# A change to a kernel

A Trainium2 kernel in raw Bass. Each change is traced through the code before it is run; then its result is given, and at the end why.

## The inputs

From the reference program:

~~~python
kernel_name = 'mk_macaron_d1_jaxref_r8_a52be8'
_drawn_inputs = setup_inputs
def setup_inputs(seed: int=0):
    np.random.seed(seed)
    _w = jnp.asarray
    def _L0_attn_setup():
        import jax, jax.numpy as jnp
        import numpy as np
        E = 256
        H = 3
        key = jax.random.key(seed)
        ks = jax.random.split(key, 6)
        B, N = (4, 256)
        x = jax.random.normal(ks[0], (B, N, E), dtype=jnp.float32)
        Wq = jax.random.normal(ks[1], (H, E, E), dtype=jnp.float32) * 0.02
        Wk = jax.random.normal(ks[2], (H, E, E), dtype=jnp.float32) * 0.02
        Wv = jax.random.normal(ks[3], (H, E, E), dtype=jnp.float32) * 0.02
        fc_w = jax.random.normal(ks[4], (E, E), dtype=jnp.float32) * 0.02
        fc_b = jax.random.normal(ks[5], (E,), dtype=jnp.float32) * 0.02
        return {'x': x, 'Wq': Wq, 'Wk': Wk, 'Wv': Wv, 'fc_w': fc_w, 'fc_b': fc_b}
    _L0_attn_in = _L0_attn_setup()
    def _L0_ffn_setup():
        import jax, jax.numpy as jnp
        import numpy as np
        B, S, H = (1, 128, 256)
        F = 128
        E = 16
        K = 2
        NS = 1
        ROUTE_SCALE = 1.0
        key = jax.random.key(seed)
        ks = jax.random.split(key, 8)
        def w(k, shape, fan_in):
            return jax.random.normal(k, shape, jnp.float32) * fan_in ** (-0.5)
        return {'hidden_states': jax.random.normal(ks[0], (B, S, H), jnp.float32), 'gate_w': w(ks[1], (H, E), H), 'expert_bias': jnp.zeros((E,), jnp.float32), 'shared_gate_w': w(ks[2], (H, F * NS), H), 'shared_up_w': w(ks[3], (H, F * NS), H), 'shared_down_w': w(ks[4], (F * NS, H), F * NS), 'experts_gate_up': w(ks[5], (E, H, 2 * F), H), 'experts_down': w(ks[6], (E, F, H), F)}
    _L0_ffn_in = _L0_ffn_setup()
    _d = {'L0_attn_x': _L0_attn_in['x'], 'L0_attn_Wq': _L0_attn_in['Wq'], 'L0_attn_Wk': _L0_attn_in['Wk'], 'L0_attn_Wv': _L0_attn_in['Wv'], 'L0_attn_fc_w': _L0_attn_in['fc_w'], 'L0_attn_fc_b': _L0_attn_in['fc_b'], 'L0_ffn_gate_w': _L0_ffn_in['gate_w'], 'L0_ffn_expert_bias': _L0_ffn_in['expert_bias'], 'L0_ffn_shared_gate_w': _L0_ffn_in['shared_gate_w'], 'L0_ffn_shared_up_w': _L0_ffn_in['shared_up_w'], 'L0_ffn_shared_down_w': _L0_ffn_in['shared_down_w'], 'L0_ffn_experts_gate_up': _L0_ffn_in['experts_gate_up'], 'L0_ffn_experts_down': _L0_ffn_in['experts_down']}
    _x0 = _d['L0_attn_x']
    _d['L0_attn_x'] = jax.random.normal(jax.random.fold_in(jax.random.key(seed), 1), (4, 512, 256), dtype=_x0.dtype)
    del _x0
    return _d
def setup_inputs(seed=0):
    import zlib
    import numpy as np
    out = dict(_drawn_inputs(seed))
    spreads = {'L0_ffn_expert_bias': (0.0, 0.1)}
    factors = {'L0_attn_Wq': 8.0,
     'L0_attn_Wk': 8.0,
     'L0_attn_Wv': 6.719,
     'L0_attn_fc_w': 7.094,
     'L0_attn_fc_b': 4.942}
    for name, (base, spread) in spreads.items():
        noise = np.random.default_rng([zlib.crc32(name.encode()), seed]).standard_normal(out[name].shape)
        drawn = base * np.exp(spread * noise) if base else spread * noise
        out[name] = jnp.asarray(drawn.astype(out[name].dtype))
    for name, factor in factors.items():
        out[name] = (out[name] * factor).astype(out[name].dtype)
    return out
~~~

## The kernel

This version passes the check below. Parts that the changes do not touch are left out, as marked.

~~~python
from contextlib import ExitStack
import numpy as np
import concourse.bass as bass
from concourse import mybir
F32 = mybir.dt.float32
F32R = mybir.dt.float32r
F16 = mybir.dt.float16
I32 = mybir.dt.int32
U32 = mybir.dt.uint32
ALU = mybir.AluOpType
ACT = mybir.ActivationFunctionType
AX = mybir.AxisListType.X
P = 128
BANK = 512
def tiles_per_word(experts):
    return 24 // (experts.bit_length() - 1)
# ... lines 17 to 19 left out
def macaron(nc, x_in, w_pack, wq, wk, wv, fc_t, fc_b, gate, bias, pack, out):
    B, N, H = x_in.shape
    T = B * N
    NT = T // P
    TB = N // P
    KH = H // P
    NW = w_pack.shape[0]
    E = NW - 1
# ... lines 28 to 41 left out
    SLOT_TILES = T * TOPK // P + E - 1
    EPS = 1e-5
    WCOLS = KH * 2 * F + H
    GU = 2 * F
    PER_LOAD = 4
    AT_LOADS = -(-SLOT_TILES // PER_LOAD)
    IN_SLAB = "a place in a slab: the expert is at most E - 1 and a rank at most the tokens routed so far"
    BOUNDED = "tile_expert is a count of is_le over E ends, held at E - 1 by a min"
    Q_SCALE = 1.0 / float(np.sqrt(H))
# ... lines 51 to 57 left out
    FOLD_PLACE = (0, 1, 0, 1, 0, 0)
    NI = SLOT_TILES
    LATE_T = (B - 1) * TB
    LATE_TILES = (LATE_T * TOPK + E - 1, TB * TOPK + E - 1)
    SPLIT_TILE = LATE_TILES[0]
    TILES = (NI, sum(LATE_TILES))
    BASE = (0, NI)
    DONE = (NI, NI + TILES[1])
    STEPS = tuple(n + LAG for n in TILES)
    SLAB_TILES = (LATE_T + 1, TB + 1)
    SLAB = sum(SLAB_TILES) * P
    SLAB_LATE = SLAB_TILES[0] * P
    TABLE = ((0, 40, 40), (80, 104, 24))
    LATE_PLACES = 8
    PAIRS_FROM = 44
    SLAB_NORM = {(2, 12 + 2 * i): i for i in range(TB)}
    SLAB_NORM.update({(3, 2 * i): TB + i for i in range(TB)})
    SLAB_NORM.update({(3, (13, 14, 16, 18)[i]): 2 * TB + i for i in range(TB)})
    SLAB_STORE = {(2, 14 + n): [(n // 2, n % 2)] for n in range(2 * TB)}
    SLAB_STORE.update({(3, 2 + n): [(TB + n // 2, n % 2)] for n in range(2 * TB)})
    SLAB_STORE.update({(3, 14 + n): [(2 * TB + n // 2, n % 2)] for n in range(2, 2 * TB)})
    SLAB_STORE[3, 15] = [(2 * TB, 0), (2 * TB, 1)]
# ... lines 80 to 86 stand in the diff
    EARLY_COMBINED = 9
    order = [E] + list(range(E))
    PAIR = 2 * P
    BATCH_PAIRS = N // PAIR
    FRONT_PAIRS = B * BATCH_PAIRS
    units = [(b, h, m) for b in range(B) for h in range(HEADS) for m in range(TB)]
    U = len(units)
    PER_BATCH = HEADS * TB
    folds = [(is_v, head) for is_v in (False, True) for head in range(HEADS)]
    pairs_of = [(t, k) for t in range(NT) for k in range(TOPK)]
    def row_value(n):
        return 16 * (n // ROWS + 1)
    y_out_value, y_stored = [], []
    total = [0] * Y_BUFS
    for r in range(2):
        for j in range(TILES[r]):
            total[j % Y_BUFS] += 16
            y_out_value.append(total[j % Y_BUFS])
            if r == 1 and j == SPLIT_TILE - 1:
                y_stored.append(list(total))
        y_stored.append(list(total))
# ... lines 108 to 117 left out
    def stage_turn(n):
        return sum(PLACE[i] == PLACE[n] for i in LOADED[:LOADED.index(n) + 1])
    x_rows = x_in.rearrange("b (t p) h -> (b t) p h", p=P)
    out_rows = out.rearrange("b (t p) h -> (b t) p h", p=P)
    xn_dram = nc.dram_tensor("xn_dram", (T, H), F32, kind="Internal").ap()
    y_dram = nc.dram_tensor("y_dram", (TILES[1] * P, H), F32, kind="Internal").ap()
    slab_dram = nc.dram_tensor("slab_dram", (E * SLAB, H), F32, kind="Internal").ap()
    pe, act, dve, pool, sp = nc.tensor, nc.scalar, nc.vector, nc.gpsimd, nc.sync
    with ExitStack() as ctx:
# ... lines 127 to 132 left out
        x_sb = sbuf("x_sb", [P, NT, H], F32)
        w_hi = sbuf("w_hi", [P, NW * WCOLS], F32R)
        w_lo = sbuf("w_lo", [P, NW * WCOLS], F32R)
        with nc.sbuf_tensor("late_pair", [P, LATE_PLACES, H], F32) as late_pair:
            pass
        with nc.sbuf_tensor("xn_all", [P, NT, H], F32) as xn_all, nc.sbuf_tensor("x_front", [P, 2, KH, N], F32R) as x_front:
            pass
        with (nc.sbuf_tensor("pick_lane", [P, len(pairs_of), P], F16) as pick_lane,
              nc.sbuf_tensor("pick_tile", [P, NT, TOPK, SLOT_TILES + 1], F16) as pick_tile):
            pass
        a_sp = sbuf("a_sp", [P, 2, HEADS, KH, H], F32R)
        b_sp = sbuf("b_sp", [P, 2, HEADS, KH, H], F32R)
        xT = sbuf("xT", [P, 2, 2, KH, N], F32R)
        g_sp = sbuf("g_sp", [P, 2, KH, N], F32R)
        with nc.sbuf_tensor("stage_more", [P, 2048], F32) as stage_more:
            pass
        with nc.sbuf_tensor("xt_late", [P, 3, 2, KH, P], F32R) as xt_late:
            pass
        e_sp = sbuf("e_sp", [P, 2, 2, N], F32R)
        v_sp = sbuf("v_sp", [P, 2, 2, H], F32R)
        stage = sbuf("stage", [P, 2 * WCOLS], F32)
        raw = sbuf("raw", [P, 2048], F32)
        route = sbuf("route", [P, 7, NT * E], F32)
        xn = sbuf("xn", [P, 2, H], F32)
        choice = sbuf("choice", [P, NT, E], F16)
        ident = sbuf("ident", [P, P], F32)
        before = sbuf("before", [P, P], F16)
# ... lines 160 to 166 left out
        token_no = sbuf("token_no", [P, NT], F32)
# ... lines 168 to 190 left out
        slab_to = sbuf("slab_to", [P, E], F32)
        zero_at = sbuf("zero_at", [P, E], I32)
        table = sbuf("table", [P, sum(t[2] for t in TABLE) * 2], I32)
        tile_of = sbuf("tile_of", [P, 4], F32)
        softmax_row = sbuf("softmax_row", [P, 3, 2, 1], F32)
        row_max, row_sum, row_inv = (softmax_row[:, i] for i in range(3))
        bank = [ctx.enter_context(nc.psum_tensor(f"bank{i}", [P, BANK], F32)) for i in range(8)]
        fcb_sb = route[:, 6, 0:H]
        stages = [buf[:, i * WCOLS:(i + 1) * WCOLS] for buf in (stage, raw, stage_more) for i in range(2)]
        fold_in = [route[:, 0:4, :].rearrange("p (m k) h -> p m k h", m=2),
                   stage_more[:, 0:1024].rearrange("p (m k h) -> p m k h", m=2, k=KH)]
        xn_late = [raw[:, at:at + H] for at in (2 * WCOLS, 2 * WCOLS + H)]
        pair_buf = stage[:].rearrange("p (i h) -> p i h", i=PAIRS)
        xt32 = [route[:, 4 + i, :].rearrange("p (k n) -> p k n", k=KH) for i in range(2)]
        front_x = [[x_front[:], xT[:, 1], xT[:, 0], g_sp[:]], [xT[:, 0], x_front[:], g_sp[:], xT[:, 1]]]
        shared_h = [xn[:].rearrange("p i h -> p (i h)"), raw[:, 2 * WCOLS:2 * WCOLS + N]]
        shared_hT = v_sp[:].rearrange("p i s h -> p (i s h)").rearrange("p (s n) -> p s n", s=2)
        late_hT = e_sp[:].rearrange("p a s n -> p (a s n)")[:, 0:2 * N].rearrange("p (s n) -> p s n", s=2)
        score_t = [route[0:E, 4:6, :].rearrange("p i n -> p (i n)"), xn[0:E].rearrange("p i h -> p (i h)")]
        first_xn = raw[:, 0:TB * H].rearrange("p (t h) -> p t h", t=TB)
# ... lines 211 to 216 stand in the diff
        here = lane_no16[:].bitcast(F32).rearrange("p (t e) -> p t e", t=TB)
        h_buf = raw[:, 1792:2048].rearrange("p (i f) -> p i f", i=2)
        ht_rows = e_sp[:].rearrange("p a s n -> p (a s n)")[:, 12 * P:16 * P].rearrange("p (i s n) -> p i s n", s=2, n=P)
        xt_rings = [xT[:, 1].rearrange("p s k n -> p (s k n)")[:, 0:6 * KH * P].rearrange(
            "p (i s k n) -> p i s k n", s=2, k=KH, n=P), xt_late[:]]
        e32 = raw[:, 0:2 * N].rearrange("p (i n) -> p i n", i=2)
        XT_BANKS, GU_BANKS, HT_BANK, Y_BANKS, FRONT_BANK, SIDE_BANK = (0, 1), (2, 3), 4, (5, 7), 6, 7
        S_BANKS, G_BANKS, V_BANK, O_BANKS = (0, 1), (2, 6), 3, (4, 5)
        FIRST_T_BANKS, FIRST_G_BANKS = (7, 0), (1, 7)
        logits_all = bank[SIDE_BANK][:, BANK - NT * E:]
        rank = bank[FRONT_BANK][:, 0:(NT + 1) * E].rearrange("p (t e) -> p t e", t=NT + 1)
        index = bank[FRONT_BANK][:, (NT + 1) * E:(NT + 1) * E + SLOT_TILES + 1]
        PACKED_AT = (NT + 1) * E + SLOT_TILES + 1
        packed = bank[FRONT_BANK][0:1, PACKED_AT:PACKED_AT + AT_LOADS * PER_LOAD]
        expert_at = top8_at[0:1].rearrange("p t k -> p (t k)").bitcast(I32)[:, 0:AT_LOADS * PER_LOAD]
        def tiles_by_expert(i, n=1):
            v = route[:, i:i + n, :].rearrange("p n (t e) -> p n t e", t=NT)
            return v[:, 0] if n == 1 else v
        score, biased, where = tiles_by_expert(0), tiles_by_expert(1), tiles_by_expert(6)
        work = tiles_by_expert(4, TOPK)
# ... lines 237 to 256 left out
        def o_tile(q):
            return bank[O_BANKS[q // 2]][:, (q % 2) * H:(q % 2 + 1) * H]
# ... lines 259 to 294 left out
        s_slab, s_slab_late, s_zero, s_zeros, s_zero_at = (sems("s_slab", TB), sem("s_slab_late"), sem("s_zero"),
                                                           sem("s_zeros"), sem("s_zero_at"))
# ... lines 297 to 328 left out
        def pe_program():
# ... lines 330 to 443 left out
            def shared_y(r, b):
# ... lines 445 to 450 left out
                at = E * WCOLS + KH * GU
                for q in range(TB):
                    if q % 2 == 0 and (b == 2 or r == 1 and b == 3):
                        pe.wait_ge(s_ssink, 2 * c - (1 if r == 0 else 3) + q // 2)
                    m = three_pass(bank[shared_y_banks(r, b)[q // 2]][:, q % 2 * H:(q % 2 + 1) * H],
                                   [[shared_turned(r, b)[:, part, q * P:(q + 1) * P] for part in range(2)]],
                                   [[w_hi[:, at:at + H], w_lo[:, at:at + H]]])
                    if q % 2 == 1:
                        m.then_inc(s_sy, 1)
            def rank_tokens(r, late):
# ... lines 461 to 466 left out
                for t in range(t0, t1):
                    m = pe.matmul(rank[:, t + 1:NT + 1, :], ones[:],
                                  choice[:, t, :].unsqueeze(1).to_broadcast([P, NT - t, E]), start=False,
                                  stop=(t == NT - 1), skip_group_check=True)
                m.then_inc(s_rank, 1)
            def rank_again(b):
# ... lines 473 to 482 left out
                for t in range(TB):
                    m = pe.matmul(dst[:, t + 1:TB + 1, :], ones[:],
                                  choice[:, t0 + t, :].unsqueeze(1).to_broadcast([P, TB - t, E]), start=False,
# ... lines 486 to 501 left out
            def index_tokens(r):
                chunks = len(pairs_of) // CHUNK
                pe.wait_ge(s_experts, r + 1)
                for c in range(chunks):
                    pe.wait_ge(s_lane, r * chunks + c + 1)
                    pe.wait_ge(s_token, r + 1)
                    for n in range(c * CHUNK, (c + 1) * CHUNK):
                        t, k = pairs_of[n]
                        m = pe.matmul(index, pick_lane[:, n, :], pick_tile[:, t, k, :], start=(n == 0),
                                      stop=(n == len(pairs_of) - 1), skip_group_check=True)
                m.then_inc(s_inv, 1)
            def fold(n):
                at = FOLD_PLACE[n]
                pe.wait_ge(s_raw[at], 32 * FOLD_PLACE[:n + 1].count(at))
# ... lines 516 to 519 left out
                for e in range(KH):
                    for k in range(KH):
                        m = pe.matmul(bank[FRONT_BANK][:, e * H:(e + 1) * H], fold_in[at][:, 0, k, e * P:(e + 1) * P],
                                      fold_in[at][:, 1, k, :], start=(k == 0), stop=(k == KH - 1))
# ... lines 524 to 535 left out
            def first_g(f, n):
                at = slice(n * PAIR, (n + 1) * PAIR)
# ... lines 538 to 543 left out
                rhs = [[xT[:, 0, part, k, at] for part in range(2)] for k in range(KH)]
                mm = three_pass(bank[FIRST_G_BANKS[f]][:, at], lhs, rhs)
# ... lines 546 to 559 left out
            def ffn(r, between):
# ... lines 561 to 563 left out
                def pick_weights(j):
# ... lines 565 to 568 left out
                    if i % PER_LOAD == 0:
                        at = TABLE[late][0] + i
                        _, expert["at"] = nc.values_load_multi_w_load_instructions(
                            (table if r == 1 else expert_at)[0:1, at:at + PER_LOAD], engines=[mybir.EngineType.PE],
                            min_val=0, max_val=(E - 1) * WCOLS, skip_runtime_bounds_check_because=BOUNDED)
                    at0 = expert["at"][i % PER_LOAD]
                    return lambda part, at, size: (w_hi, w_lo)[part][:, bass.ds(at0 + at, size)]
                for s in range(STEPS[r]):
# ... lines 577 to 614 left out
                    if d >= 0:
# ... lines 616 to 623 left out
                        three_pass(bank[Y_BANKS[d % 2]][:, 0:H], lhs,
                                   [[w(0, KH * GU, H), w(1, KH * GU, H)]]).then_inc(s_y, 1)
# ... lines 626 to 653 left out
            def attn_values(u, b, h, m):
# ... lines 655 to 662 left out
                three_pass(bank[V_BANK][:, 0:H], lhs, rhs).then_inc(s_v, 1)
# ... lines 664 to 776 left out
        def act_program():
# ... lines 778 to 848 left out
            def fold_split(n):
# ... lines 850 to 852 left out
                act.mul(dst[:, 0, head], bank[FRONT_BANK][:, 0:KH * H].rearrange("p (k h) -> p k h", k=KH),
# ... lines 854 to 867 left out
                        act.wait_ge(s_attn_t, t - TB + 1)
                        if b >= 2 and q == 1:
                            act.wait_ge(s_v, PER_BATCH * (b - 1))
                            act.wait_ge(s_s, PER_BATCH * (b - 1))
                        elif b == 1 and q == 1:
                            act.wait_ge(s_gu, NI)
                        act.copy(xT[:, b % 2, 0, :, (q - 1) * P:q * P],
                                 bank[SIDE_BANK][:, 0:KH * P].rearrange("p (k n) -> p k n", k=KH)).then_inc(
                                     s_attn_hi, 1)
                    yield
            def ffn(r, between):
                base, NI = BASE[r], TILES[r]
                xt_ring = xt_rings[r]
                for s in range(STEPS[r]):
                    d, g, v = s - LAG, s - 1, s - H_LAG
                    if 0 <= v < NI:
                        act.wait_ge(s_hT, base + v + 1)
                        if v >= 2:
                            act.wait_ge(s_y, base + v - 1)
                        elif r == 1:
                            act.wait_ge(s_o, U)
# ... lines 889 to 894 stand in the diff
                            act.wait_ge(s_o, U if s == 2 else U - 1)
                        act.copy(xt_ring[:, s % 3, 0], bank[XT_BANKS[s % 2]][:, 0:KH * P].rearrange(
                            "p (k n) -> p k n", k=KH)).then_inc(s_xt_hi, 1)
                    if 0 <= g < NI:
                        act.wait_ge(s_gu, base + g + 1)
                        if g >= 2:
                            act.wait_ge(s_hT, base + g - 1)
                        elif r == 0:
                            act.wait_ge(s_slo, EARLY_SHARED)
                        else:
                            for i in range(2):
                                act.wait_ge(s_xn_late[i], 16 * LATE_T // 2)
                            act.wait_ge(s_prev_t, LATE_T)
                        act.activation(h_buf[:, g % 2, :], bank[GU_BANKS[g % 2]][:, 0:F], ACT.Silu).then_inc(s_silu, 1)
                    if d >= 0 and not dve_copies(r, d):
                        if dve_copies(r, d - 1):
                            act.wait_ge(s_y_copy, base + d)
                        act.wait_ge(s_y, base + d + 1)
                        if r == 0 and d in (0, 3):
                            act.wait_ge(s_wlo_dve, splits_by(14 + d // 3, True))
                        if d >= Y_BUFS:
# ... lines 916 to 918 left out
                        act.copy(y_buf[r][:, d % Y_BUFS, :], bank[Y_BANKS[d % 2]][:, 0:H]).then_inc(s_y_copy, 1)
# ... lines 920 to 1014 left out
            for u, b, h, m, early, late, nxt in attention_units():
# ... lines 1016 to 1036 left out
                act.mul(v_sp[:, i, 0, :], bank[V_BANK][:, 0:H], row_inv[:, i, :]).then_inc(s_v_hi, 1)
# ... lines 1038 to 1048 left out
        def dve_program():
# ... lines 1050 to 1055 left out
            def split_weight(n):
                cols = slice(order[n] * WCOLS, (order[n] + 1) * WCOLS)
                dve.wait_ge(s_whi, LOADED.index(n) + 1)
# ... lines 1059 to 1062 left out
            def first_scale(n):
# ... lines 1064 to 1068 left out
                dve.tensor_scalar(variance[:, cols], moments[:, cols, 1], EPS, None, ALU.add).then_inc(s_var[1], 1)
            def norm_scale(k, b):
# ... lines 1071 to 1075 left out
                dve.tensor_scalar(variance[:, cols], moments[:, cols, 1], EPS, None, ALU.add).then_inc(s_var[k], 1)
# ... lines 1077 to 1121 left out
            def shared_sink(r, b, halves=(0, 1)):
                c = r * B + b
                for half in halves:
# ... lines 1125 to 1134 left out
                    dve.scalar_tensor_tensor(out=rows, in0=bank[shared_y_banks(r, b)[half]][:].rearrange("p (i h) -> p i h", i=2), scalar=0.5,
                                             in1=rows, op0=ALU.mult, op1=ALU.add).then_inc(s_ssink, 1)
            def choose(r, t0, t1):
# ... lines 1138 to 1148 left out
                else:
                    dve.wait_ge(s_neg_exp, t1 // TB)
                    chained(dve.tensor_scalar(score[:, t0:t1], score[:, t0:t1], 1.0, None, ALU.add))
# ... lines 1152 to 1154 left out
                dve.tensor_tensor(biased[:, t0:t1], scores, bias_sb[:].unsqueeze(1).to_broadcast([P, n, E]),
                                  ALU.add).then_inc(s_biased, 1)
# ... lines 1157 to 1168 left out
                for k in range(TOPK):
# ... lines 1170 to 1172 left out
                    dve.tensor_tensor(dst, expert_nos[r].unsqueeze(1).to_broadcast([P, n, E]),
                                      top8_at[:, t0:t1, k:k + 1].to_broadcast([P, n, E]), ALU.is_equal).then_inc(
# ... lines 1175 to 1177 left out
                dve.tensor_tensor(choice[:, t0:t1], picks[r][:, 0, t0:t1],
                                  second[:, t0:t1] if r == 0 else picks[r][:, 1, t0:t1], ALU.add).then_inc(s_choice, 1)
# ... lines 1180 to 1183 left out
            def slab_rows(b):
# ... lines 1185 to 1188 left out
                dve.tensor_tensor(here, ranks[:, 0:TB, :], slab_to[:].unsqueeze(1).to_broadcast([P, TB, E]),
                                  ALU.add).then_inc(s_route, 1)
                routed += 1
                dve.wait_ge(s_route, routed)
                chained(dve.tensor_tensor(slab_to[:], slab_to[:], ranks[:, TB, :], ALU.add))
                if b == B - 1:
                    yield
                chained(dve.tensor_tensor(reach[:], picks[1][:, :, t0:t1], here.unsqueeze(1).to_broadcast([P, TOPK, TB, E]),
                                          ALU.mult))
                chained(dve.tensor_reduce(addr[:, :, t0:t1], reach[:], AX, ALU.add))
                dve.tensor_copy(addr_i[:, :, t0:t1], addr[:, :, t0:t1]).then_inc(s_addr, 1)
                yield
            def row_again(t):
                dve.wait_ge(s_slab[t % TB], 16 * TOPK * (t // TB))
                if t < TB:
                    dve.wait_ge(s_comb, NT * TOPK)
                norm_rows(slab_src[:, t % TB, :], t).then_inc(s_again, 1)
            def slab_side(u, b, late):
                t = SLAB_NORM.get((b, u % PER_BATCH * 2 + late))
                if t is not None:
# ... lines 1209 to 1215 stand in the diff
                yield
                chained(dve.tensor_tensor_scan(ends[:], unround[:], rounded[:], 0.0, ALU.add, ALU.add))
                chained(dve.tensor_scalar(tile_of[:, 2:3], ends[:, E:E + 1], float(-P), tile_start, ALU.add, ALU.min))
                chained(dve.tensor_scalar(tile_le[:, 0:E - 1], ends[:, 1:E], tile_of[:, 2:3], None, ALU.is_le))
                if late:
                    yield
                chained(dve.tensor_reduce(tile_of[:, 0:1], tile_le[:, 0:E - 1], AX, ALU.add))
                chained(dve.tensor_tensor(tile_le[:, 0:E - 1], tile_le[:, 0:E - 1], ends[:, 1:E], ALU.mult))
                chained(dve.tensor_reduce(tile_of[:, 3:4], tile_le[:, 0:E - 1], AX, ALU.max))
                chained(dve.tensor_scalar(tile_of[:, 3:4], tile_of[:, 2:3], tile_of[:, 3:4], 1.0 / P, ALU.subtract,
                                          ALU.mult))
                dve.scalar_tensor_tensor(out=tile_of[:, 1:2], in0=tile_of[:, 0:1], scalar=float(SLAB // P),
                                         in1=tile_of[:, 3:4], op0=ALU.mult, op1=ALU.add).then_inc(s_counted, 1)
                yield
            def write_table(late):
                experts_at, rows_at, n = TABLE[late]
                src = bank[FRONT_BANK if late else SIDE_BANK][0:1, 0:2 * n]
                dve.wait_ge(s_packed, 2 + late)
                dve.tensor_scalar(table[0:1, experts_at:experts_at + n], src[:, 0:n], float(WCOLS), None, ALU.mult).then_inc(
                    s_route, 1)
                nonlocal routed
                routed += 1
                dve.wait_ge(s_route, routed)
                dve.tensor_scalar(table[0:1, rows_at:rows_at + n], src[:, n:2 * n], float(P),
                                  float(SLAB_LATE if late else 0), ALU.mult, ALU.add).then_inc(s_experts, 1)
            def pair_slots(late):
                t0, t1 = (LATE_T, NT) if late else (0, LATE_T)
                shape = [P, TOPK, t1 - t0, E]
                first = SPLIT_TILE * P - SLAB_LATE if late else 0
                chained(dve.scalar_tensor_tensor(out=slab_to[:], in0=starts, scalar=float(first), in1=slab_at[:],
                                                 op0=ALU.add, op1=ALU.subtract))
                if late:
                    dve.wait_ge(s_score, 2)
                chained(dve.tensor_tensor(work[:, :, t0:t1], picks[1][:, :, t0:t1],
                                          slab_to[:].unsqueeze(1).unsqueeze(1).to_broadcast(shape), ALU.mult))
                if late:
                    yield
                chained(dve.tensor_reduce(slot[:, :, t0:t1], work[:, :, t0:t1], AX, ALU.add))
                chained(dve.tensor_tensor(slot[:, :, t0:t1], slot[:, :, t0:t1], addr[:, :, t0:t1], ALU.add))
                dve.tensor_copy(slot_i[:, :, t0:t1], slot[:, :, t0:t1]).then_inc(s_slots, 1)
                if not late:
                    chained(dve.tensor_scalar(slab_to[:], slab_at[:], float(SLAB_LATE), None, ALU.add))
                yield
            def slots(r):
                nonlocal routed
                dve.wait_ge(s_rank, 2)
                chained(dve.tensor_scalar(rounded[:, 1:], rank[:, NT, :], (P + 1) / 2.0, ROUND, ALU.max, ALU.add))
                chained(dve.tensor_tensor_scan(ends[:], unrounds[r], rounded[:], 0.0, ALU.add, ALU.add))
                chained(dve.tensor_tensor(where, rank[:, 0:NT, :], starts.unsqueeze(1).to_broadcast([P, NT, E]),
                                          ALU.add))
                chained(dve.tensor_tensor(work, picks[r], where.unsqueeze(1).to_broadcast([P, TOPK, NT, E]), ALU.mult))
                chained(dve.tensor_reduce(slot[:], work, AX, ALU.add))
                chained(dve.tensor_scalar(tiles[r], slot[:], (1 - P) / 2.0, ROUND, ALU.add, ALU.add))
                chained(dve.scalar_tensor_tensor(out=lane[:], in0=tiles[r], scalar=ROUND, in1=slot[:],
                                                 op0=ALU.subtract, op1=ALU.subtract))
            def count_experts(r):
                chained(dve.tensor_scalar(tile_les[r], end, tile_start, None, ALU.is_le))
                chained(dve.tensor_reduce(counted[r], tile_les[r], AX, ALU.add))
                dve.tensor_scalar(tile_expert, counted[r], float(E - 1), None, ALU.min).then_inc(s_counted, 1)
            def pick_tiles(r):
# ... lines 1276 to 1282 left out
                dve.tensor_tensor(pick_tile[:], tile_at[:].unsqueeze(1).unsqueeze(1).to_broadcast(shape),
                                  tiles[r].rearrange("p k t -> p t k").unsqueeze(3).to_broadcast(shape),
                                  ALU.is_equal).then_inc(s_tile_at, 1)
            def scale_tokens(r):
                dve.wait_ge(s_tile_at, r + 1)
                flat = pick_tile[:].rearrange("p t k n -> p t (k n)")
                dve.tensor_tensor(flat, flat, token_no[:].unsqueeze(2).to_broadcast([P, NT, TOPK * (SLOT_TILES + 1)]),
                                  ALU.mult).then_inc(s_token, 1)
            def pick_lanes(r, c):
                shape = [P, CHUNK // TOPK, TOPK, P]
                t0, t1 = c * CHUNK // TOPK, (c + 1) * CHUNK // TOPK
                dve.tensor_tensor(
                    pick_lane[:, c * CHUNK:(c + 1) * CHUNK, :].rearrange("p (t k) l -> p t k l", k=TOPK),
                    lane_nos[r].unsqueeze(1).unsqueeze(1).to_broadcast(shape),
                    lane[:, :, t0:t1].rearrange("p k t -> p t k").unsqueeze(3).to_broadcast(shape),
                    ALU.is_equal).then_inc(s_lane, 1)
            def experts(r):
# ... lines 1300 to 1303 left out
            def indexed(r):
                dve.wait_ge(s_inv, r + 1)
                dve.tensor_copy(gather_at[:], index).then_inc(s_indexed, 1)
            def routing_weights(r, t0, t1):
# ... lines 1308 to 1312 left out
                chained(dve.tensor_tensor(work[:, :, t0:t1], picks[r][:, :, t0:t1],
                                          score[:, t0:t1].unsqueeze(1).to_broadcast([P, TOPK, t1 - t0, E]), ALU.mult))
                chained(dve.tensor_reduce(weight[:, :, t0:t1], work[:, :, t0:t1], AX, ALU.add))
# ... lines 1316 to 1318 left out
                chained(dve.tensor_tensor(total, weight[:, 0, t0:t1], weight[:, 1, t0:t1], ALU.add))
                chained(dve.tensor_scalar(total, total, 1e-20, None, ALU.add))
# ... lines 1321 to 1326 left out
            def fold_split(n):
# ... lines 1328 to 1330 left out
                dve.scalar_tensor_tensor(out=dst[:, 1, head],
                                         in0=bank[FRONT_BANK][:, 0:KH * H].rearrange("p (k h) -> p k h", k=KH),
                                         scalar=scale, in1=dst[:, 0, head].bitcast(F32), op0=ALU.mult,
                                         op1=ALU.subtract).then_inc(s_fold_lo, 1)
            def combine(r, t, ks=range(TOPK)):
                for k in ks:
# ... lines 1337 to 1351 left out
                    dve.scalar_tensor_tensor(out=x_sb[:, t, :],
                                             in0=pair_buf[:, n % PAIRS, :] if r == 0 else late_pair[:, n % LATE_PLACES, :],
                                             scalar=weight[:, k, t:t + 1], in1=x_sb[:, t, :], op0=ALU.mult,
                                             op1=ALU.add).then_inc(s_comb, 1)
# ... lines 1356 to 1365 left out
            def first_lo(n):
                at = slice(n * PAIR, (n + 1) * PAIR)
                dve.wait_ge(s_first_hi, n + 1)
                dve.tensor_tensor(xT[:, 0, 1, :, at],
                                  bank[FIRST_T_BANKS[n]][:].rearrange("p (k n) -> p k n", k=KH),
                                  xT[:, 0, 0, :, at].bitcast(F32), ALU.subtract).then_inc(s_first_lo, 1)
# ... lines 1372 to 1414 left out
            def ffn(r, between):
                base, NI = BASE[r], TILES[r]
                xt_ring = xt_rings[r]
                for s in range(STEPS[r]):
# ... lines 1419 to 1432 left out
                    if d >= 0 and dve_copies(r, d):
# ... lines 1434 to 1436 left out
                        dve.tensor_copy(y_buf[r][:, d % Y_BUFS, :], bank[Y_BANKS[d % 2]][:, 0:H]).then_inc(s_y_copy, 1)
# ... lines 1438 to 1443 left out
            def attn_out(w):
# ... lines 1445 to 1448 left out
                for q in range(TB):
# ... lines 1450 to 1454 left out
                    dve.tensor_tensor(x_sb[:, t, :], x_sb[:, t, :], o_tile(q), ALU.add).then_inc(s_mix_add, 1)
# ... lines 1456 to 1522 left out
            chained(dve.tensor_scalar(slab_at[:], expert_no[:], float(SLAB), None, ALU.mult))
            chained(dve.tensor_copy(slab_to[:], slab_at[:]))
            chained(dve.tensor_scalar(tile_at[:], tile_at[:], float(P), ROUND, ALU.mult, ALU.add))
# ... lines 1526 to 1553 left out
            experts(0)
# ... lines 1555 to 1579 left out
            for u, b, h, m, early, late, nxt in attention_units():
# ... lines 1581 to 1598 left out
                dve.scalar_tensor_tensor(out=v_sp[:, i, 1, :], in0=bank[V_BANK][:, 0:H], scalar=row_inv[:, i, :],
# ... lines 1600 to 1632 left out
        def pool_program():
# ... lines 1634 to 1644 left out
            pool.iota(token_no[:], [[P, NT]], base=0, channel_multiplier=1, allow_small_or_imprecise_dtypes=True)
# ... lines 1646 to 1652 left out
            def split_weight(n):
                cols = slice(order[n] * WCOLS, (order[n] + 1) * WCOLS)
                pool.wait_ge(s_whi, LOADED.index(n) + 1)
# ... lines 1656 to 1665 left out
            def front_rstd(b):
                cols = slice(b * TB, (b + 1) * TB)
                pool.wait_ge(s_aggr[0], (b + 1) * TB)
                pool.tensor_scalar(variance[:, cols], moments[:, cols, 1], EPS, None, ALU.add).then_inc(s_front_var, 1)
# ... lines 1670 to 1678 left out
            def gather_pair(r, t):
# ... lines 1680 to 1687 left out
                for k in range(TOPK):
                    n = t * TOPK + k
                    at = bass.IndirectOffsetOnAxis(ap=slot_i[:, k, t:t + 1].bitcast(U32), axis=0)
                    if r == 0:
                        if n >= PAIRS:
                            pool.wait_ge(s_comb, n - PAIRS + 1)
                        pool.indirect_dma_start(pair_buf[:, n % PAIRS, :], None, y_dram[0:NI * P, :], at).then_inc(
                            s_pair[n % PAIRS], 16)
                    else:
# ... lines 1697 to 1699 left out
                            pool.wait_ge(s_xt, BASE[1] + PAIRS_FROM + n)
                        pool.indirect_dma_start(late_pair[:, n % LATE_PLACES, :], None,
                                                y_dram[0:(SPLIT_TILE if t < LATE_T else TILES[1]) * P, :], at).then_inc(
                            s_late[n % LATE_PLACES], 16)
            def slab_row(t, k):
                if k == 0 and t % TB == 0:
                    pool.wait_ge(s_addr, t // TB + 1)
                if t < LATE_T:
                    pool.wait_ge(s_again, t + 1)
                src, done = (slab_src[:, t % TB, :], s_slab[t % TB]) if t < LATE_T else (xn_all[:, t, :], s_slab_late)
                pool.indirect_dma_start(slab_dram, bass.IndirectOffsetOnAxis(
                    ap=addr_i[:, k, t:t + 1].bitcast(U32), axis=0), src, None).then_inc(done, 16)
            def slab_side(u, b, late):
                at = (b, u % PER_BATCH * 2 + late)
                for t, k in SLAB_STORE.get(at, ()):
                    slab_row(t, k)
                if at == ZEROS_AT:
                    pool.wait_ge(s_comb, NT * TOPK)
                    pool.memset(zero_rows, 0.0).then_inc(s_zeros, 1)
            def first_front():
                for t in range(TB):
# ... lines 1721 to 1726 stand in the diff
                    pool.tensor_tensor(x_sb[:, t, :], x_sb[:, t, :], fcb_sb, ALU.add).then_inc(s_fcb_add, 1)
            def attn_front(b):
                for q in range(TB + 1):
                    if q < TB:
                        gather_pair(0, b * TB + q)
                    else:
                        norm_scale(1, b)
                    yield
                for q in range(TB + 1):
                    if q > 0:
                        t = b * TB + q - 1
                        pool.wait_ge(s_xn_attn, t - TB + 1)
                        pool.tensor_tensor(x_sb[:, t, :], x_sb[:, t, :], fcb_sb, ALU.add).then_inc(s_fcb_add, 1)
                    yield
            def load(n):
                if n == 0:
                    pool.wait_ge(s_xn_out, 16 * B)
                    pool.wait_ge(s_wlo_pool, splits_by(LAST_SPLIT - 1, False))
                    pool.wait_ge(s_wlo_dve, splits_by(5, True))
                    pool.wait_ge(s_indexed, 1)
                if n == FIRST_ROWS:
# ... lines 1748 to 1762 left out
                yield
                yield from prev_front()
            for b in range(B):
                front_rstd(b)
            for n in range(NW):
                if n not in DVE_SPLITS and n != LAST_SPLIT:
                    split_weight(n)
            ffn()
            first_front()
            attn_side = [None] + [attn_front(b) for b in range(1, B)]
            ffn_side = [None] + [previous_front(b) for b in range(1, B)]
            for u, b, h, m, early, late, nxt in attention_units():
                i = u % 2
                side_pieces(u, b, attn_side, ffn_side)
                slab_side(u, b, 0)
                pool.wait_ge(s_e_hi, u + 1)
                pool.tensor_tensor(e_sp[:, i, 1, :], e32[:, i, :], e_sp[:, i, 0, :].bitcast(F32),
                                   ALU.subtract).then_inc(s_e_lo, 1)
                side_pieces_late(u, b, ffn_side)
                slab_side(u, b, 1)
# ... lines 1783 to 1788 stand in the diff
                    slab_row(t, k)
            for t in range(NT):
                gather_pair(1, t)
        def sp_program():
            clear = {}
            def load_x(b):
                sp.dma_start(x_sb[:, b * TB:(b + 1) * TB, :],
                             x_rows[b * TB:(b + 1) * TB].rearrange("t p h -> p t h")).then_inc(s_x[b], 16)
            def load_weight(n):
                turn = stage_turn(n)
                if turn > 1:
                    last = [i for i in LOADED[:LOADED.index(n)] if PLACE[i] == PLACE[n]][-1]
                    if last in DVE_SPLITS:
                        sp.wait_ge(s_wlo_dve, splits_by(last, True))
                    else:
                        sp.wait_ge(s_wlo_pool, splits_by(last, False))
                sp.dma_start(stages[PLACE[n]], w_pack[order[n]]).then_inc(s_stage[PLACE[n]], 16)
            def store_batch(b):
                sp.wait_ge(s_row_norm, (b + 1) * TB)
                sp.dma_start(xn_dram[b * N:(b + 1) * N, :].rearrange("(t p) h -> p t h", p=P),
                             xn_all[:, b * TB:(b + 1) * TB, :]).then_inc(s_xn_out, 16)
            def reload_batch(b):
                sp.wait_ge(s_g, 2 * B * HEADS)
                for i in range(2):
                    sp.wait_ge(s_xn_late[i], 16 * (b + 1) * TB // 2)
                sp.dma_start(xn_all[:, b * TB:(b + 1) * TB, :],
                             xn_dram[b * N:(b + 1) * N, :].rearrange("(t p) h -> p t h", p=P)).then_inc(s_reload, 16)
            def prev_front(b):
                for q in range(TB + 2):
                    if q < TB:
                        t = b * TB + q
                        sp.wait_ge(s_xn_prev, t + 1)
                        if t == 0:
                            for i in range(ROWS):
                                sp.wait_ge(s_row[i], row_value(NI - ROWS + (i - NI) % ROWS))
                        sp.dma_start(xn_dram[t * P:(t + 1) * P, :], xn_late[t % 2]).then_inc(s_xn_late[t % 2], 16)
                    yield
            def load_fold(n):
                is_v, head = folds[n]
                left, right = (wv[head], fc_t) if is_v else (wq[head], wk[head])
                if n == 0:
                    sp.wait_ge(s_weights, 1)
                elif n == 1:
                    sp.wait_ge(s_wlo_pool, splits_by(NW - 1, False))
                    sp.wait_ge(s_wlo_dve, splits_by(NW - 1, True))
                else:
                    sp.wait_ge(s_fold, n - 1 if n < len(folds) - 1 else n)
                at = FOLD_PLACE[n]
                sp.dma_start(fold_in[at][:, 0], left.rearrange("(k p) h -> p k h", p=P)).then_inc(s_raw[at], 16)
                sp.dma_start(fold_in[at][:, 1], right.rearrange("(k p) h -> p k h", p=P)).then_inc(s_raw[at], 16)
            def load_row(n, rows):
                late = n >= SPLIT_TILE
                i = n - SPLIT_TILE if late else n
                if n == 0:
                    sp.wait_ge(s_comb, NT * TOPK)
                    for stored in s_slab:
                        sp.wait_ge(stored, 16 * TOPK * (B - 1))
# ... lines 1846 to 1852 stand in the diff
                    _, rows["at"] = nc.values_load_multi_w_load_instructions(
                        table[0:1, at:at + PER_LOAD], engines=[mybir.EngineType.SP], min_val=0,
                        max_val=E * SLAB - P, skip_runtime_bounds_check_because=IN_SLAB)
                if n >= ROWS:
# ... lines 1857 to 1867 stand in the diff
                            max_val=E * SLAB - P, skip_runtime_bounds_check_because=IN_SLAB)
                    sp.dma_start(slab_dram[bass.ds(clear["at"][e % PER_LOAD], P), :], zero_rows).then_inc(s_zero, 16)
            def ffn(r, between):
                rows, loaded = {}, 0
                for s in range(STEPS[r]):
                    d = s - LAG
                    if r == 1:
                        while loaded < min(s + ROWS, TILES[1]):
                            load_row(loaded, rows)
                            loaded += 1
                    if d >= 0:
                        sp.wait_ge(s_y_copy, BASE[r] + d + 1)
                        if r == 1 and d == 0:
                            for i in range(PAIRS):
                                sp.wait_ge(s_pair[i], pairs_read[0][i])
                        sp.dma_start(y_dram[d * P:(d + 1) * P, :], y_buf[r][:, d % Y_BUFS, :]).then_inc(
                            s_y_out[d % Y_BUFS], 16)
                    between(s)
            def attn_front(b):
                for q in range(2 * TB + 3):
                    yield
            def previous_front(b):
                yield
                yield
                yield
                yield from prev_front(b - 1)
                yield
                yield
# ... lines 1896 to 1902 stand in the diff
                    yield
# ... lines 1904 to 1911 stand in the diff
                    if t >= AHEAD:
                        q = t - AHEAD
                        sp.wait_ge(s_comb, NT * TOPK + (q + 1) * TOPK)
                        sp.wait_ge(s_ssink, 2 * B + q // 2 + 1)
                        sp.dma_start(out_rows[q], x_sb[:, q, :]).then_inc(s_out, 16)
                    yield
            load_x(0)
            load_weight(0)
            load_weight(1)
            for b in range(1, B):
                load_x(b)
            for n in range(2, STAGES):
                load_weight(n)
            load_weight(6)
            store_batch(0)
            load_weight(7)
            store_batch(1)
            load_weight(8)
            store_batch(2)
            store_batch(3)
            for n in LOADED[9:]:
                load_weight(n)
            load_fold(0)
            sp.dma_start(fcb_sb, fc_b).then_inc(s_fcb, 16)
            def between1(s):
                if s in FOLD_LOADS:
                    load_fold(FOLD_LOADS[s])
            ffn(0, between1)
            load_fold(len(folds) - 1)
# ... lines 1941 to 1946 stand in the diff
            ffn(1, late_front)
            run(tail2())
            sp.wait_ge(s_out, 16 * NT)
        pool_program()
        sp_program()
        act_program()
        pe_program()
        dve_program()
def kernel(L0_attn_x, L0_attn_Wq, L0_attn_Wk, L0_attn_Wv, L0_attn_fc_w, L0_attn_fc_b, L0_ffn_gate_w,
           L0_ffn_expert_bias, L0_ffn_shared_gate_w, L0_ffn_shared_up_w, L0_ffn_shared_down_w,
           L0_ffn_experts_gate_up, L0_ffn_experts_down):
    import concourse.bacc as bacc
    from concourse.bass_utils import run_bass_kernel_spmd
    shared_gu = np.concatenate([L0_ffn_shared_gate_w, L0_ffn_shared_up_w], axis=1)[None]
    gate_up = np.concatenate([L0_ffn_experts_gate_up, shared_gu])
    down = np.concatenate([L0_ffn_experts_down, np.asarray(L0_ffn_shared_down_w)[None]])
    nw, hidden, gu = gate_up.shape
    gate_up = gate_up.reshape(nw, hidden // P, P, gu).transpose(0, 2, 1, 3).reshape(nw, P, -1)
    arrays = {
        "x": L0_attn_x,
        "w_pack": np.concatenate([gate_up, down], axis=2),
# ... lines 1968 to 1975 left out
    experts, per = nw - 1, tiles_per_word(nw - 1)
    tile = np.arange(P)[:, None]
    words = np.arange(-(-(L0_attn_x.shape[0] * L0_attn_x.shape[1] * 2 // P + experts - 1) // per))[None]
    arrays["pack"] = np.where(tile // per == words, float(experts) ** (tile % per), 0.0).astype(np.float32)
# ... lines 1980 to 1986 left out
~~~

## The check

Each version is built for the chip and then run in the instruction-level simulator with its race detector on. The run must end, and the outputs must be finite and agree with the reference within bounds. A version can fail by a data race, a semaphore race, a deadlock, NaN or inf, wrong values, a read of memory that it has not written, or a refusal by the build. The simulator fills memory that was never written with NaN and refuses most reads of bytes that still belong to an earlier tile.

## Change 1, to the kernel above

~~~diff
--- before.py
+++ after.py
@@ -80,7 +80,7 @@
     SCATTER_FROM = 18
     SCATTER_EVERY = 2
     ZEROS_AT = (3, 3)
-    CLEAR_STEPS = tuple(range(18, 18 + E))
+    CLEAR_UNITS = tuple(range(8, 8 + E))
     RETURN_FROM = 27
     RETURN_EVERY = 2
     COMBINE_FROM = 48
@@ -211,6 +211,7 @@
         row_buf = [raw[:, 0:1024].rearrange("p (i h) -> p i h", i=ROWS), stage[:, 0:1024].rearrange("p (i h) -> p i h", i=ROWS)]
         y_buf = [pair_buf, raw[:, 0:Y_BUFS * H].rearrange("p (i h) -> p i h", i=Y_BUFS)]
         zero_rows = stage[:, 1024:1024 + H]
+        late_zeros = raw[:, 1024:1024 + H]
         slab_src = stage[:, 0:1024].rearrange("p (i h) -> p i h", i=TB)
         late_logits = bank[6][:, 0:TB * E]
         addr, addr_i = tile_sb, lane[:].bitcast(I32)
@@ -889,6 +890,8 @@
                         act.copy(ht_rows[:, v % 2, 0], bank[HT_BANK][:, 0:P]).then_inc(s_hT_hi, 1)
                     if s < NI:
                         act.wait_ge(s_xt, base + s + 1)
+                        if r == 1 and s == 0:
+                            act.wait_ge(s_zero, 16 * 2 * E)
                         if s >= 3:
                             act.wait_ge(s_gu, base + s - 2)
                         elif r == 1:
@@ -1209,7 +1212,8 @@
                     row_again(t)
             def tile_table(late):
                 first = SLAB_LATE if late else 0
-                dve.tensor_scalar(zero_at[:], slab_to[:], token_no[:, 0:1], None, ALU.add).then_inc(s_zero_at, 1)
+                if not late:
+                    dve.tensor_scalar(zero_at[:], slab_to[:], token_no[:, 0:1], None, ALU.add).then_inc(s_zero_at, 1)
                 chained(dve.scalar_tensor_tensor(out=rounded[:, 1:], in0=slab_to[:], scalar=(P - 1) / 2.0 - first,
                                                  in1=slab_at[:], op0=ALU.add, op1=ALU.subtract))
                 chained(dve.tensor_scalar(rounded[:, 1:], rounded[:, 1:], (P + 1) / 2.0, ROUND, ALU.max, ALU.add))
@@ -1721,6 +1725,7 @@
                     gather_pair(0, t)
                 for n in range(BATCH_PAIRS):
                     first_rstd(n)
+                pool.memset(late_zeros, 0.0).then_inc(s_zeros, 1)
                 pool.wait_ge(s_first_xn, TB)
                 pool.wait_ge(s_fcb, 16)
                 for t in range(TB):
@@ -1783,6 +1788,7 @@
             run(ffn_side[B - 1])
             norm_scale(2, B - 1)
             pool.wait_ge(s_row_norm, NT + TB)
+            pool.wait_ge(s_zero, 16 * 2 * E)
             for t in range(LATE_T, NT):
                 for k in range(TOPK):
                     pool.wait_ge(s_xt, BASE[1] + SCATTER_FROM + SCATTER_EVERY * ((t - LATE_T) * TOPK + k))
@@ -1846,7 +1852,7 @@
                 if late and i == 0:
                     sp.wait_ge(s_slab_late, 16 * TOPK * TB)
                 if i == 0:
-                    sp.wait_ge(s_zero, 16 * (2 * E if late else E))
+                    sp.wait_ge(s_zero, 16 * 2 * E)
                     sp.wait_ge(s_experts, 2 + late)
                 if i % PER_LOAD == 0:
                     at = TABLE[late][1] + i
@@ -1857,11 +1863,15 @@
                     sp.wait_ge(s_xt, BASE[1] + n - ROWS + 1)
                 sp.dma_start(row_buf[1][:, n % ROWS, :], slab_dram[bass.ds(rows["at"][i % PER_LOAD], P), :]).then_inc(
                     s_row_late[n % ROWS], 16)
-            def clear_rest(late, experts):
-                if experts[0] == 0:
-                    sp.wait_ge(s_zero_at, 1 + late)
-                    sp.wait_ge(s_zeros, 1)
-                for e in experts:
+            def clear_late(e):
+                sp.wait_ge(s_zeros, 1)
+                at = e * SLAB + SLAB_LATE
+                sp.dma_start(slab_dram[at:at + N, :].rearrange("(t p) h -> p t h", p=P),
+                             late_zeros.unsqueeze(1).to_broadcast([P, TB, H])).then_inc(s_zero, 16)
+            def clear_rest():
+                sp.wait_ge(s_zero_at, 1)
+                sp.wait_ge(s_zeros, 2)
+                for e in range(E):
                     if e % PER_LOAD == 0:
                         _, clear["at"] = nc.values_load_multi_w_load_instructions(
                             zero_at[0:1, e:e + PER_LOAD], engines=[mybir.EngineType.SP], min_val=0,
@@ -1896,7 +1906,7 @@
                 yield
                 if b == B - 1:
                     yield
-                    clear_rest(False, range(E))
+                    clear_rest()
                     yield
                     yield
                     yield
@@ -1904,8 +1914,6 @@
             def late_front(s):
                 if s in (3, 5, 7):
                     reload_batch((s - 3) // 2)
-                if s in CLEAR_STEPS:
-                    clear_rest(True, [CLEAR_STEPS.index(s)])
             def tail2():
                 AHEAD = 2
                 for t in range(NT + AHEAD):
@@ -1941,6 +1949,8 @@
             attn_side = [None] + [attn_front(b) for b in range(1, B)]
             ffn_side = [None] + [previous_front(b) for b in range(1, B)]
             for u, b, h, m, early, late, nxt in attention_units():
+                if u in CLEAR_UNITS:
+                    clear_late(CLEAR_UNITS.index(u))
                 side_pieces(u, b, attn_side, ffn_side)
                 side_pieces_late(u, b, ffn_side)
             run(ffn_side[B - 1])
~~~

### Trace

1. Hunks in order.
- `CLEAR_STEPS` (18..33) becomes `CLEAR_UNITS` = 8..23, for E = 16.
- `late_zeros` names `raw[:, 1024:1280]`.
- ACT `ffn` gains `act.wait_ge(s_zero, 16 * 2 * E)` at r = 1, s = 0.
- `tile_table` writes `zero_at` and increments `s_zero_at` only for the early call.
- Pool `first_front` memsets `late_zeros` and increments `s_zeros`.
- Pool waits `s_zero` 512 before the late scatters.
- `load_row` waits 512 at both i = 0 places.
- SP gains `clear_late(e)`. `clear_rest` loses its arguments and waits `s_zeros` 2. `late_front` loses its clears, and the unit loop calls `clear_late`.

2. Sizes. B = 4, N = 512, H = 256, TB = 4, NT = 16, LATE_T = 12, P = 128. `SLAB_TILES` = (13, 5), so SLAB = 2304 rows and SLAB_LATE = 1664. `clear_late(e)` covers rows e·2304 + 1664 up to e·2304 + 2176. For e = 0 that is 1664..2175, for e = 7 it is 17792..18303, and for e = 15 it is 36224..36735, inside E·SLAB = 36864. The view `"(t p) h -> p t h"` is [128, 4, 256], as is the source `late_zeros.unsqueeze(1).to_broadcast([P, TB, H])`. Both are F32. The Trainium skill allows a DMA source to repeat and forbids only a repeated destination element, which this destination lacks. Both operands are legal.

3. Are 512 rows enough, given a fifth late tile? `tile_table` forms count + 63.5, takes the max with 64.5 and rounds. The tile budget 8 + 15 = 23 late tiles agrees with rounding to multiples of 128 and at least one tile per expert. Count 0 gives one tile, 128 gives one, 129 gives two, 512 gives four. A token picks an expert at most once, so a count is at most 512 and tile offsets are 0..3. Surplus table entries are held by `ends[E] - P`, inside the last real tile. Every row that a late `load_row` can read lies in the cleared 512. An empty expert's tile is also cleared.

4. The early part keeps its old clear: one 128-row block from `slab_to`, at most e·SLAB + 1536 + 128 = e·SLAB + 1664. It ends where the late block starts. `zero_at` is written while `slab_to` still holds the early ends, because `pair_slots(False)` moves `slab_to` to `slab_at + SLAB_LATE` afterwards. The late call no longer overwrites `zero_at`, so its SP register loads face no second writer.

5. Removed late increment of `s_zero_at`: the old `wait_ge(s_zero_at, 1 + late)` went with it, and the remaining wait is for 1. On DVE the next instruction reads `slab_to`, last written through `chained`; the removed one produced only `zero_at`. No count is left short.

6. Who writes `late_zeros` before the DMA reads it? Pool memsets it with `then_inc(s_zeros, 1)` in `first_front()`, before the unit loop. SP waits `s_zeros` 1. The second increment is the `zero_rows` memset at (3, 3), u = 37, on the same engine after many waits. Could wait 1 be met by the wrong memset? No: Pool reaches it only after `first_front` and after `s_e_hi` and `s_comb` waits. `clear_rest` waits 2, so both are done.

7. Does the memset overwrite live bytes? WCOLS = 768, so weight place 3 is `raw[768:1536]`, and columns 1024..1279 belong to it. `row_buf[0]` slot 3 is raw 768..1023, in that same place; its gathers in `load` are issued by Pool and need those splits finished. `load(0)` prints `s_wlo_pool` and `s_wlo_dve` waits; the waits at `FIRST_ROWS` are left out. Pool reaches `first_front` after its whole `ffn()`. Other printed users miss the columns: `first_xn` and `e32` stop at 1024, `xn_late` and `shared_h[1]` start at 1536, `h_buf` at 1792. Folding uses `route` and `stage_more`. No live reader appears.

8. What writes the columns next? `y_buf[1]` is `raw[:, 0:Y_BUFS*H]`. Y_BUFS is left out; above 4 it covers `late_zeros`. ACT now waits `s_zero` 512 at s = 0 of `ffn(1)`, before its first X copy. A DVE copy into `y_buf[1]` waits `s_y`, which needs PE matmuls on that X copy. All 32 clears have landed before either engine writes there.

9. Count of `s_zero`: 16 late plus 16 early clears, 16 each, totals 512 = 16·2·16. Every wait asks for the full total, so a partial sum of several DMAs in flight cannot satisfy one, which is the hazard the Trainium skill describes for shared DMA semaphores.

10. Is there a cycle? SP at u = 8 waits for Pool's first memset, preceded by `gather_pair(0, 0..3)` and `first_rstd`. SP has finished `ffn(0)` and the last fold load by then, so round-0 stores are issued. SP at `clear_rest` waits for Pool u = 37 and DVE's early `tile_table`; neither waits on `s_zero`. Pool's new wait follows its unit loop and `s_row_norm`, and ACT's sits in `ffn(1)`; SP issues every clear before its own `ffn(1)`. No later SP work is needed for 512. The cycle does not form.

11. Can a late clear erase a late row? The late `slab_row` calls follow `pool.wait_ge(s_zero, 16 * 2 * E)`, so the scatters start after the zeros land. Late `load_row` also waits `s_slab_late` 128. This write-after-write pair is ordered.

12. Early scatters, from (2, 14) at u = 31, have no wait on the u = 8..23 clears. Do they share bytes? Early addresses are e·SLAB + rank with rank below 1536; the clears start at 1664. The early clears start at `slab_to`, past the early ranks. So actual rows are disjoint. A detector that took an indirect scatter as touching all of `slab_dram` would object, since the new clear has a static address. In the preceding version, however, scatters after `s_xt` `BASE[1]` + 18 run beside unordered early `load_row` reads of `slab_dram`, and successive scatters carry no mutual wait. That favours actual rows being compared, though it does not prove it.

13. Weighing: coverage, counts and buffer lifetimes close. The riskiest access is the late clear of `slab_dram`, closed against late scatters by Pool's new `s_zero` wait and against early ones by rows 1664 and up. The remaining risk is the race detector's view of indirect addresses, or a use of `raw` in the left-out lines. The forecast is a pass.

Verdict before the run: it passes the check (chance of passing: 80 in 100).

### Result

The version passed the check.

## Why change 1 passed

A near version read memory that it had not written, or went out of bounds:

~~~text
RuntimeError: Attempt to read data for sbuf tensor xt_late (id: 19) accessed memory that's potentially conflicting with
  - e_sp (line 128, 
~~~

From that version to this one:

~~~diff
--- before.py
+++ after.py
@@ -212,5 +212,5 @@
         y_buf = [pair_buf, raw[:, 0:Y_BUFS * H].rearrange("p (i h) -> p i h", i=Y_BUFS)]
         zero_rows = stage[:, 1024:1024 + H]
-        late_zeros = xt_late[:, 0, 0].rearrange("p k n -> p (k n)").bitcast(F32)
+        late_zeros = raw[:, 1024:1024 + H]
         slab_src = stage[:, 0:1024].rearrange("p (i h) -> p i h", i=TB)
         late_logits = bank[6][:, 0:TB * E]
~~~

The fragile point is where the zeros live between Pool's `pool.memset(late_zeros, 0.0)` in `first_front` and the SP clears at units 8 to 23. `late_zeros = raw[:, 1024:1024 + H]` keeps it right. `raw` comes from a plain `sbuf(...)`, and the printed users active in those units miss columns 1024 to 1279: `e32` stops at 1024 and `xn_late` starts at 1536. `y_buf[1]` may cover them, but ACT's `act.wait_ge(s_zero, 16 * 2 * E)` in `ffn(1)` holds it back until all 32 clears have landed.

The near version put the zeros in `xt_late[:, 0, 0]`. `xt_late` is opened with `nc.sbuf_tensor` and closed by `pass`, so `e_sp`, allocated next, reuses its bytes: 6144 per partition under 8192. The near version's zeros fall on the first 256 columns of `e_sp[:, 0, 0, :]`. The write to that part is left out, but Pool reads `e_sp[:, i, 0, :]` after `s_e_hi` in every unit, so the even units from 0 on fill it, before the last clears. The message names this pair: a read of `xt_late` conflicting with `e_sp`. The deciding rule comes from the message and the check's statement: most reads of bytes that now belong to another tensor are refused, this DMA read among them. The code adds that the zeros must outlive their last DMA read. What the near version would store on a chip is not run.

The trace in hindsight. The forecast was right. Steps 6 to 8 decided it: the memset precedes the reads through `s_zeros`, the printed users "miss the columns", and `y_buf[1]` waits for 512. Step 7 rested on the left-out waits at `FIRST_ROWS`, step 8 on unprinted `Y_BUFS` and DVE's unprinted `s_y` wait, step 4 on an unprinted call order. The pass settles for the simulator the doubt of step 12, that the detector might treat an indirect scatter as touching all of `slab_dram`, and the risk from left-out uses of `raw`.

To carry over. When a change parks constant data in a reused buffer for later DMA reads, list every tensor sharing those bytes, including ones allocated after a `with nc.sbuf_tensor(...): pass`, and check that none is written between the memset and the last read.
